# A change to a kernel

A Trainium2 kernel in raw Bass. Each change is traced through the code before it is run; then its result is given, and at the end why.

## The inputs

The reference program's inputs, by name, type and shape:

~~~text
x: float32 [4, 512, 512]
fside_BxSx1_0: float32 [4, 512, 1]
cond_2048: float32 [4, 512]
L1_cond_ada_w: float32 [512, 3072]
L1_cond_ada_b: float32 [3072]
L1_cond_qkv_w: float32 [512, 6144]
L1_cond_qkv_b: float32 [6144]
L1_cond_out_w: float32 [2048, 512]
L1_cond_out_b: float32 [512]
L1_cond_ffn_w1: float32 [512, 2048]
L1_cond_ffn_b1: float32 [2048]
L1_cond_ffn_w2: float32 [2048, 512]
L1_cond_ffn_b2: float32 [512]
~~~

## The kernel

This version passes the check below. Parts that the changes do not touch are left out, as marked.

~~~python
from contextlib import ExitStack
import numpy as np
import concourse.bass as bass
from concourse import mybir
F32 = mybir.dt.float32
F32R = mybir.dt.float32r
I32 = mybir.dt.int32
U16 = mybir.dt.uint16
BF16 = mybir.dt.bfloat16
F16 = mybir.dt.float16
ALU = mybir.AluOpType
ACT = mybir.ActivationFunctionType
AX = mybir.AxisListType
P = 128
B, T, D = 4, 512, 512
H, DH = 16, 128
F = 2048
KTOP = 5120
EPS = 1e-6
SCALE = DH ** -0.5
C = D // P
NT = T // P
KC = F // P
HALF = 1024
QUAD = 4
NHALF = 48
NQKV = 24
NUNIT = 12
STEPS = 32
LEVEL = 16
NCOUNT = T * T // P // 2
# ... lines 32 to 37 stand in the diff
_at = 0
for _name, _n in (("bq", H), ("bk", H), ("bv", H), ("ob", C), ("b1", KC), ("b2", C),
                  ("ada_b", 6 * C), ("s", B * NT), ("cond", C * B)):
    COLS[_name] = (_at, _at + _n)
# ... lines 42 to 49 stand in the diff
SLOTS = bisection_slots()
RANK_SLOT = ("mlp_out", 1, 2)
LN1_SLOT = ("mlp_out", 3, 1)
ADA_STEP = 8
def places():
# ... lines 55 to 60 left out
    for unit in range(NUNIT):
        for j in range(2):
            place[unit_half(unit, j)] = (unit % 2, j)
# ... lines 64 to 72 left out
def unit_half(unit, j):
    return 22 + j if unit == 0 else NQKV + 2 * unit + j
PLACE = places()
def block_kernel(nc, x, cond, weights, ada_w, cols, out):
    ctx = ExitStack()
    with ctx:
# ... lines 79 to 91 left out
        xm = new("xm", [P, NT, D], F32)
        adj = new("adj", [P, NT, D], F32)
# ... lines 94 to 96 left out
        xT = new("xT", [P, 2, C, T], F32R)
        wraw = new("wraw", [P, 2, HALF], F32)
        w = new("w", [P, 2, 2, 2 * HALF], F32R)
        qk = new("qk", [P, 2, 2, T], F32R)
        act_at = room(2 * KC * T * 4)
        act = at("act", [P, 2, KC, T], F32R, act_at)
        adaw = at("adaw", [P, C, 6 * D], F32, act_at)
        prob_at = room(NT * T * 4)
        prob = at("prob", [P, NT, T], F32, prob_at)
        xr = at("xr", [P, NT, D], F32, prob_at)
        pt_at = room(2 * NT * T * 4)
        probT = at("probT", [P, 2, NT, T], F32R, pt_at)
        low = at("low", [P, NT * T], F32, pt_at)
        eqm = at("eqm", [P, NT * T], BF16, pt_at + NT * T * 4)
        gtm = at("gtm", [P, NT * T], BF16, pt_at + NT * T * 6)
        v_at = room(2 * 2 * NT * T * 4)
        v = at("v", [P, 2, 2, NT, QUAD * DH], F32R, v_at)
        yT = at("yT", [P, C, T], F32, v_at)
        z = at("z", [P, NT, D], F32, v_at + 8192)
        x2 = at("x2", [P, NT, D], F32, v_at + 16384)
        tmp = at("tmp", [P, 4, T], F32, v_at + 24576)
        tb = new("tb", [P, T], F32)
# ... lines 119 to 125 left out
        before = new("before", [P, P], F16)
        ada = new("ada", [P, 6 * C, B], F32)
        ada1 = new("ada1", [P, 2 * C], F32)
        ada2 = new("ada2", [P, 4 * C], F32)
# ... lines 130 to 137 left out
        meanvar = new("meanvar", [P, NT, 2], F32)
        var = new("var", [P, NT], F32)
        std = new("std", [P, NT], F32)
        rstd = new("rstd", [P, NT], F32)
        newt = new("newt", [P, NT], F32)
# ... lines 143 to 150 left out
        def col(name, i):
            return small[:, COLS[name][0] + i:COLS[name][0] + i + 1]
        bank = [ctx.enter_context(nc.psum_tensor(f"bank{i}", [P, 512], F32)) for i in range(8)]
        def total(step):
            return bank[6 if step < HEAD_STEPS else 3]
        def sem(name):
            return ctx.enter_context(nc.semaphore(name))
        small_in, ada_in, xn_in, tb_in = sem("small_in"), sem("ada_in"), sem("xn_in"), sem("tb_in")
        xr_in = sem("xr_in")
        raw_in = [sem("raw_in0"), sem("raw_in1")]
        ident_zero, consts_ready = sem("ident_zero"), sem("consts_ready")
        w_hi, w_ready = sem("w_hi"), sem("w_ready")
        ada_done = sem("ada_done")
        q_done, k_done, v_done, pv_done = sem("q_done"), sem("k_done"), sem("v_done"), sem("pv_done")
        q_hi, k_hi, v_hi, o_hi = sem("q_hi"), sem("k_hi"), sem("v_hi"), sem("o_hi")
        q_lo, k_lo, v_lo, o_lo = sem("q_lo"), sem("k_lo"), sem("v_lo"), sem("o_lo")
        scores, nbias_ready, exp_done, prob_ready = (sem("scores"), sem("nbias_ready"),
                                                     sem("exp_done"), sem("prob_ready"))
        pt_done, pt_hi, pt_lo = sem("pt_done"), sem("pt_hi"), sem("pt_lo")
        y_done, y_gated, y_back = sem("y_done"), sem("y_gated"), sem("y_back")
        var_ready, std_ready, z_ready = sem("var_ready"), sem("std_ready"), sem("z_ready")
        zt_done, xt_full, xt_hi, xt_lo = sem("zt_done"), sem("xt_full"), sem("xt_hi"), sem("xt_lo")
        f_done, g_done, h_hi, h_lo = sem("f_done"), sem("g_done"), sem("h_hi"), sem("h_lo")
        y2_done, y2_gated, y2_back, out_ready = (sem("y2_done"), sem("y2_gated"), sem("y2_back"),
                                                 sem("out_ready"))
        xmax_ready, xexp_done, adj_ready, diag_done = (sem("xmax_ready"), sem("xexp_done"),
                                                       sem("adj_ready"), sem("diag_done"))
        cand_ready, counted_v, counted_s, total_ready = (sem("cand_ready"), sem("counted_v"),
# ... lines 179 to 185 stand in the diff
        STORE_CREDIT = 16
        Y2_CREDIT = C
        block = ctx.enter_context(nc.Block())
        x_seq = x.rearrange("b (p i) d -> b p (i d)", p=P)
        out_seq = out.rearrange("b (p i) d -> b p (i d)", p=P)
# ... lines 191 to 195 left out
        def w_wait(eng, b, n):
            eng.wait_ge(w_ready, b * NHALF + (n + 1 + W_CREDIT))
        @block.sync
        def _(sp):
            pairs = weights.rearrange("(m s) p n -> m s p n", s=2)
            def load_halves(b, lo, hi):
                with sp.Fori(lo // 2, hi // 2) as m:
                    for slot in range(2):
                        wait_apart(sp, w_ready, b * NHALF + m * 2 + (slot + W_CREDIT - 1))
                        src = pairs[bass.ds(m, 1), slot].rearrange("a p n -> (a p) n")
                        sp.dma_start(wraw[:, slot, :], src).then_inc(raw_in[slot], 16)
            def load_x(b):
                sp.dma_start(rank, seq(x_seq, b)).then_inc(xn_in, 16)
                row = cond[b:b + 1, :] if isinstance(b, int) else cond[bass.ds(b, 1), :]
                sp.dma_start(tb[:, :], row.to_broadcast([P, T])).then_inc(tb_in, 16)
            def load_x_again(b):
                sp.dma_start(xr[:, :, :].rearrange("p i d -> p (i d)"), seq(x_seq, b)).then_inc(xr_in, 16)
            def store(b):
                wait_apart(sp, out_ready, b + 1)
                sp.dma_start(seq(out_seq, b), x2[:, :, :].rearrange("p i d -> p (i d)"))\
# ... lines 216 to 242 left out
        def _(pool):
# ... lines 244 to 248 left out
            nc.gpsimd.affine_select(out=ident[:, :], in_=ident[:, :], compare_op=ALU.not_equal, fill=1.0,
                                    base=0, pattern=[[-1, P]], channel_multiplier=1).then_inc(consts_ready, 1)
            nc.gpsimd.affine_select(out=before[:, :], in_=ones[:, :], compare_op=ALU.is_gt, fill=0.0,
                                    base=0, pattern=[[1, P]], channel_multiplier=-1).then_inc(consts_ready, 1)
            pool.sem_inc(w_ready, W_CREDIT)
            def clear_diagonal(t):
                wait_apart(pool, adj_ready, t + 1)
                nc.gpsimd.affine_select(out=adj[:, :, :], in_=adj[:, :, :], compare_op=ALU.not_equal,
                                        fill=minus_inf, base=0, pattern=[[-1, NT], [1, T]],
                                        channel_multiplier=-NT).then_inc(diag_done, 1)
            def split_lo(b, n):
                region, half = PLACE[n]
                span = slice(half * HALF, (half + 1) * HALF)
                pool.wait_ge(w_hi, b * NHALF + (n + 1))
                nc.gpsimd.tensor_tensor(w[:, region, 1, span], wraw[:, n % 2, :],
                                        w[:, region, 0, span].bitcast(F32), ALU.subtract)\
                    .then_inc(w_ready, 1)
            def add_greater(t):
# ... lines 267 to 269 left out
                nc.gpsimd.tensor_tensor(x_rows, x_rows, gtm[:, :], ALU.add).then_inc(x_gt_ready, 1)
            def sequence(b, last=False):
                for n in range(NHALF):
                    if n == unit_half(NUNIT - 1, 0) and not last:
# ... lines 274 to 283 left out
        def _(act_e):
            def topk_exp(t):
                for i in range(NT):
                    act_e.wait_ge(xmax_ready, t * NT + (i + 1))
                    ins = nc.scalar.activation(adj[:, i, :], adj[:, i, :], ACT.Exp, bias=nxmax[:, i:i + 1],
                                               accum_out=nxsum[:, i:i + 1])
                ins.then_inc(xexp_done, 1)
            def topk_count(t, step):
                src = keys16[:, NCOUNT:, 1] if step < LEVEL else low[:, NCOUNT:]
                act_e.wait_ge(cand_ready, t * STEPS + (step + 1))
# ... lines 294 to 308 stand in the diff
                act_e.wait_ge(freed, count)
                act_e.wait_ge(raw_in[n % 2], b * (16 * NHALF // 2) + 16 * (n // 2 + 1))
                nc.scalar.copy(w[:, region, 0, half * HALF:(half + 1) * HALF], wraw[:, n % 2, :])\
                    .then_inc(w_hi, 1)
            def split_v(b, q, *halves_of_it):
                for j in halves_of_it or (0, 1):
                    if q:
                        split_hi(b, v_half(q, j), v_done, b * H + QUAD * q)
                    else:
                        split_hi(b, v_half(q, j), y2_done, b * C + (Y2_CREDIT - 1))
            def split_qk(b, h):
                if h >= 2:
                    split_hi(b, qk_half(h), k_done, b * H + (h - 1))
                else:
                    split_hi(b, qk_half(h), y2_done, b * C + Y2_CREDIT)
            def split_unit(b, u, *halves_of_it):
                for half in halves_of_it or (0, 1):
                    n = unit_half(u, half)
                    if u == 0:
                        split_hi(b, n, v_done, b * H + H)
# ... lines 329 to 335 stand in the diff
                        split_hi(b, n, y2_done, b * C + (Y2_CREDIT + u - 9))
            def v_part(b, idx):
                act_e.wait_ge(v_done, b * H + (idx + 1))
                if idx == QUAD:
                    act_e.wait_ge(out_stored, b * 16 + STORE_CREDIT)
                bk = bank[4 + idx] if idx < 4 else bank[7]
                nc.scalar.copy(v[:, (idx // 4) % 2, 0, idx % 4, :], bk[:, :]).then_inc(v_hi, 1)
            def qk_part(b, h):
                act_e.wait_ge(q_done, b * H + (h + 1))
                nc.scalar.activation(qk[:, 0, 0, :], bank[4 if h else 1][:, :], ACT.Identity,
                                     bias=col("bq", h))\
                    .then_inc(q_hi, 1)
                act_e.wait_ge(k_done, b * H + (h + 1))
                nc.scalar.activation(qk[:, 1, 0, :], bank[5 if h else 2][:, :], ACT.Identity,
                                     bias=col("bk", h))\
                    .then_inc(k_hi, 1)
            def head(b, h, last):
                for i in range(NT):
                    act_e.wait_ge(nbias_ready, b * (H * NT) + (h * NT + i + 1))
                    nc.scalar.activation(prob[:, i, :], bank[i][:, :], ACT.Exp, bias=nbias[:, i:i + 1],
# ... lines 356 to 362 left out
                for j in range(NT):
                    act_e.wait_ge(pt_done, b * (H * NT) + (h * NT + j + 1))
                    nc.scalar.copy(probT[:, 0, j, :], bank[j][:, :]).then_inc(pt_hi, 1)
# ... lines 366 to 373 left out
                nc.scalar.activation(act[:, 0, h, :], bank[6][:, :], ACT.Identity, bias=col("bv", h))\
                    .then_inc(o_hi, 1)
                refill(b, h, 1)
            def refill(b, h, half):
                if h in (3, 7):
                    split_v(b, h // QUAD + 2, half)
                elif h == 11:
                    split_unit(b, 0, half)
            def sequence(b, last=False):
# ... lines 383 to 391 left out
                def next_count(place):
                    step = SLOTS.get(place)
                    if not last and step is not None and step + 1 < STEPS:
                        topk_count(b + 1, step + 1)
                split_unit(b, 2, 0)
                next_count(("out", 1, 3))
                split_unit(b, 2, 1)
                for u in (2, 3):
                    for r in range(4):
# ... lines 401 to 409 stand in the diff
                    act_e.wait_ge(f_done, b * KC + (f + 1))
                    if f >= 4:
                        act_e.wait_ge(h_lo, b * KC + (f - 3))
                    nc.scalar.activation(tmp[:, f % 4, :], bank[4 + f % 4][:, :], ACT.Gelu,
                                         bias=col("b1", f)).then_inc(g_done, 1)
                    nc.scalar.activation(act[:, 0, f, :], bank[4 + f % 4][:, :], ACT.Gelu,
                                         bias=col("b1", f)).then_inc(h_hi, 1)
# ... lines 417 to 420 left out
                for u in range(4):
                    for r in range(4):
                        next_count(("mlp_out", u, r))
                        if r == 1 and u < 3:
                            split_unit(b, 9 + u, 1)
# ... lines 426 to 436 stand in the diff
                topk_count(0, step)
            split_v(0, 0)
            ln_root(0)
            ln_hi(0, ada1[:, 0:C], ada1[:, C:2 * C])
# ... lines 441 to 444 left out
        def _(dve):
            V = nc.vector
            def count(t, step):
                src = keys16[:, :NCOUNT, 1] if step < LEVEL else low[:, :NCOUNT]
                with nc.allow_low_precision(reason=EXACT):
                    V.tensor_scalar(passed_v, src, cand[:, :], None, op0=ALU.is_ge, op1=ALU.add,
                                    accum_out=cnt_v[:, :]).then_inc(counted_v, 1)
            def start_level(t, step):
                V.memset(cand[:, :], TOP_BIT - 0.5).then_inc(cand_ready, 1)
                dve.drain()
                count(t, step)
            def topk_rowmax(t):
# ... lines 457 to 462 left out
                src = small[:, COLS["s"][0]:COLS["s"][1]].rearrange("p (b i) -> p b i", b=B)
                V.tensor_copy(scur[:, :], src[:, t, :] if isinstance(t, int) else
                              src[:, bass.ds(t, 1), :].rearrange("p a i -> p (a i)"))
            def topk_softmax(t):
                dve.wait_ge(xexp_done, t + 1)
                V.reciprocal(rinv[:, :], nxsum[:, :])
                dve.drain()
                for i in range(NT):
                    V.tensor_scalar(adj[:, i, :], adj[:, i, :], rinv[:, i:i + 1], float(np.float32(T ** -0.5)),
                                    ALU.mult, ALU.mult)
            def topk_adj(t):
                dve.drain()
                dve.wait_ge(tb_in, t * 16 + 16)
                for i in range(NT):
                    ins = V.scalar_tensor_tensor(adj[:, i, :], tb[:, :], scur[:, i:i + 1], adj[:, i, :],
                                                 ALU.mult, ALU.mult)
                ins.then_inc(adj_ready, 1)
            def topk_keys(t, lo, hi):
                if lo == 0:
                    dve.wait_ge(diag_done, t + 1)
                for i in range(lo, hi):
                    part = keys[:, i * T:(i + 1) * T]
                    V.tensor_scalar(flip, part, 31, -(1 << 31), ALU.arith_shift_right, ALU.bitwise_or)
                    dve.drain()
                    V.tensor_tensor(part, part, flip, ALU.bitwise_xor)
                    dve.drain()
# ... lines 489 to 492 left out
            def topk_move(t, step):
                dve.wait_ge(total_ready, t * STEPS + (step + 1))
                bit = TOP_BIT / (1 << step % LEVEL)
                V.tensor_scalar(step_up[:, :], total(step)[:, 0:1], float(KTOP - P * NCOUNT // 2) - 0.5, bit,
                                ALU.is_gt, ALU.mult)
                dve.drain()
                move = V.scalar_tensor_tensor(cand[:, :], step_up[:, :], -bit / 2, cand[:, :], ALU.add, ALU.add)
                if step % LEVEL != LEVEL - 1:
                    move.then_inc(cand_ready, 1)
                dve.drain()
                if step == LEVEL - 1:
                    V.tensor_scalar(low[:, :], keys16[:, :, 1], cand[:, :], float(1 << 17),
                                    ALU.subtract, ALU.mult)
                    dve.drain()
                    V.tensor_tensor(low[:, :], low[:, :], keys16[:, :, 0], ALU.add)
                    dve.drain()
                    start_level(t, step + 1)
                elif step == STEPS - 1:
                    with nc.allow_low_precision(reason=EXACT):
                        V.tensor_scalar(eqm[:, :], low[:, :], cand[:, :], None, op0=ALU.is_equal, op1=ALU.add,
                                        accum_out=n_eq[:, :])
                        V.tensor_scalar(gtm[:, :], low[:, :], cand[:, :], None, op0=ALU.is_gt, op1=ALU.add,
                                        accum_out=n_gt[:, :]).then_inc(ties_counted, 1)
            def topk_mask(t):
                dve.wait_ge(ranks_ready, t + 1)
                V.tensor_scalar(need[:, :], bank[3][:, 0:1], -1.0, float(KTOP), ALU.mult, ALU.add)
                V.tensor_copy(rank0[:, :], bank[3][:, 1:2])
                dve.drain()
                V.tensor_tensor_scan(rank, eqm[:, :], eqm[:, :], rank0[:, :], ALU.add, ALU.max)
                dve.drain()
                V.scalar_tensor_tensor(eqm[:, :], rank, need[:, :], eqm[:, :], ALU.is_le, ALU.mult)
                dve.drain()
                dve.wait_ge(x_gt_ready, t + 1)
                V.tensor_tensor(xm[:, :, :].rearrange("p i d -> p (i d)"),
# ... lines 527 to 559 stand in the diff
                V.tensor_tensor(v[:, (idx // 4) % 2, 1, idx % 4, :], bk[:, :],
                                v[:, (idx // 4) % 2, 0, idx % 4, :].bitcast(F32), ALU.subtract).then_inc(v_lo, 1)
            def biased_lo(dst, src, bias, hi):
                return V.scalar_tensor_tensor(dst, src, bias, hi.bitcast(F32), ALU.add, ALU.subtract)
            def qk_part(b, h):
                dve.wait_ge(q_hi, b * H + (h + 1))
                biased_lo(qk[:, 0, 1, :], bank[4 if h else 1][:, :], col("bq", h), qk[:, 0, 0, :]).then_inc(q_lo, 1)
                dve.wait_ge(k_hi, b * H + (h + 1))
                biased_lo(qk[:, 1, 1, :], bank[5 if h else 2][:, :], col("bk", h), qk[:, 1, 0, :]).then_inc(k_lo, 1)
# ... lines 569 to 582 left out
            def head(b, h, last):
                tile = h * NT
                for i in range(NT + 1):
                    if i < NT:
                        dve.wait_ge(scores, b * (H * NT) + (tile + i + 1))
                        V.reduce_max(rowmax[:, i:i + 1], bank[i][:, :], AX.X)
                    if i:
                        dve.wait_ge(exp_done, b * (H * NT) + (tile + i))
                        V.reciprocal(rinv[:, i - 1:i], rowsum[:, i - 1:i])
                    dve.drain()
                    if i < NT:
                        V.tensor_scalar(nbias[:, i:i + 1], rowmax[:, i:i + 1], -SCALE, None, ALU.mult)\
                            .then_inc(nbias_ready, 1)
                    if i:
                        V.tensor_scalar(prob[:, i - 1, :], prob[:, i - 1, :], rinv[:, i - 1:i], None, ALU.mult)\
# ... lines 598 to 602 left out
                for j in range(NT):
                    dve.wait_ge(pt_hi, b * (H * NT) + (tile + j + 1))
                    V.tensor_tensor(probT[:, 1, j, :], bank[j][:, :], probT[:, 0, j, :].bitcast(F32),
                                    ALU.subtract).then_inc(pt_lo, 1)
                if not last:
                    topk_under_head(b + 1, h)
                if h + QUAD < H:
# ... lines 610 to 618 stand in the diff
                V.tensor_tensor(act[:, 1, f, :], tmp[:, f % 4, :], act[:, 0, f, :].bitcast(F32),
                                ALU.subtract).then_inc(h_lo, 1)
            def sequence(b, last=False):
                src = ada[:, 2 * C:6 * C, b] if isinstance(b, int) else \
                    ada[:, 2 * C:6 * C, bass.ds(b, 1)].rearrange("p c a -> p (c a)")
                V.tensor_copy(ada2[:, :], src)
                for idx in range(3):
                    v_part(b, idx)
                qk_part(b, 0)
                v_part(b, 3)
                for h in range(H):
                    head(b, h, last)
# ... lines 631 to 665 stand in the diff
                for f in range(KC):
                    step_at(("mlp_in", f // 4, f % 4))
                    if f:
                        hidden_lo(b, f - 1)
                hidden_lo(b, KC - 1)
                for u in range(4):
                    for r in range(4):
                        if u and r == 0:
# ... lines 674 to 692 stand in the diff
                V.tensor_copy(ada1[:, :], src)
            topk_rowmax(0)
            topk_softmax(0)
            topk_adj(0)
            topk_keys(0, 0, NT)
# ... lines 698 to 702 left out
            V.tensor_tensor(ada[:, :, :], bank[0][:, 0:6 * C * B].rearrange("p (m b) -> p m b", b=B),
                            ada_b.unsqueeze(2).to_broadcast([P, 6 * C, B]), ALU.add)
            dve.drain()
            for part in (1, 4):
                V.tensor_scalar(ada[:, part * C:(part + 1) * C, :], ada[:, part * C:(part + 1) * C, :],
                                1.0, None, ALU.add)
            dve.drain()
            next_modulation(0)
            topk_mask(0)
            row_stats(xm, 0, 0, D)
            normalise(0, xm, 1)
            modulate_lo(0)
            V.memset(newt[:, :], 0.0).then_inc(o_lo, 1)
# ... lines 716 to 719 left out
        def _(pe):
            def mm3(dst, w_hi_ap, w_lo_ap, x_hi_ap, x_lo_ap, first, last):
                pe.matmul(dst, w_hi_ap, x_hi_ap, start=first, stop=False)
                pe.matmul(dst, w_hi_ap, x_lo_ap, start=False, stop=False)
                return pe.matmul(dst, w_lo_ap, x_hi_ap, start=False, stop=last)
# ... lines 725 to 727 left out
                pe.matmul(total(step)[:, 0:1], ones[:, :], cnt_v[:, :], start=True, stop=False)
                pe.matmul(total(step)[:, 0:1], minus_half[:, :], cnt_s[:, :], start=False, stop=True)\
                    .then_inc(total_ready, 1)
            def take_ranks(t):
                pe.wait_ge(ties_counted, t + 1)
# ... lines 733 to 744 stand in the diff
                return mm3(bk[:, :], xT[:, 0, c, rows], xT[:, 1, c, rows], w[:, 0, 0, part], w[:, 0, 1, part],
                           c == 0, c == C - 1)
            def first_v_tiles(b):
# ... lines 748 to 754 stand in the diff
                            ins.then_inc(v_done, 1)
            def v_tile(b, idx):
                q, m = idx // 4, idx % 4
                if idx >= QUAD:
                    pe.wait_ge(v_lo, b * H + idx)
                for c in range(C):
                    if m == 0 and c % 2 == 0:
                        w_wait(pe, b, v_half(q, c // 2))
                    ins = v_mm(bank[7], m, c)
                ins.then_inc(v_done, 1)
            def qk_proj(b, h):
                w_wait(pe, b, qk_half(h))
                for which, done in ((0, q_done), (1, k_done)):
                    bk = bank[(4 if h else 1) + which]
                    if h == 1:
                        pe.wait_ge(v_lo, b * H + (which + 1))
                    for c in range(C):
                        part = slice((h % 2) * HALF + c * 2 * P + which * P, (h % 2) * HALF + c * 2 * P + which * P + P)
                        ins = mm3(bk[:, :], w[:, 1, 0, part], w[:, 1, 1, part], xT[:, 0, c, :], xT[:, 1, c, :],
                                  c == 0, c == C - 1)
                    ins.then_inc(done, 1)
            def head(b, h, last):
                pe.wait_ge(q_lo, b * H + (h + 1))
                pe.wait_ge(k_lo, b * H + (h + 1))
                for i in range(NT):
                    rows = slice(i * P, (i + 1) * P)
                    mm3(bank[i][:, :], qk[:, 0, 0, rows], qk[:, 0, 1, rows], qk[:, 1, 0, :], qk[:, 1, 1, :],
# ... lines 782 to 788 left out
                if h == H - 1:
                    wide(b, "out", 0, 9, KC - 1, y_done)
                    wide(b, "out", 1, 0, 6, y_done)
                pe.wait_ge(prob_ready, b * (H * NT) + (h * NT + NT))
                for j in range(NT):
                    for i in range(NT):
                        ins = pe.transpose(bank[j][:, i * P:(i + 1) * P], prob[:, i, j * P:(j + 1) * P], ident[:, :])
                    ins.then_inc(pt_done, 1)
                if h + QUAD < H:
                    v_tile(b, h + QUAD)
                elif h < H - 1:
                    wide(b, "out", 0, 3 * (h + QUAD - H), 3 * (h + QUAD - H) + 3, y_done)
                else:
                    wide(b, "out", 1, 6, 8, y_done)
# ... lines 803 to 806 left out
                if 0 <= step < HEAD_STEPS and not last:
                    pe.wait_ge(cand_ready, (b + 1) * STEPS + (step + 2))
                for j in range(NT):
                    pe.wait_ge(pt_lo, b * (H * NT) + (h * NT + j + 1))
                    part = slice(m * P, (m + 1) * P)
# ... lines 812 to 823 stand in the diff
                        w_wait(pe, b, unit_half(unit, kc // 8))
                    if phase == "out" and kc >= KC - 2:
                        pe.wait_ge(o_lo, b * H + (kc + 2))
                    if phase == "mlp_out" and kc == 0:
                        pe.wait_ge(h_hi, b * KC + (KC - 3 + u))
# ... lines 829 to 836 stand in the diff
                if last:
                    return
                if place in SLOTS:
                    take_total(b + 1, SLOTS[place])
                if place == RANK_SLOT:
                    take_ranks(b + 1)
                if place == LN1_SLOT:
# ... lines 844 to 863 stand in the diff
                        if f % 4 == 0 and c % 2 == 0:
                            w_wait(pe, b, unit_half(4 + f // 4, c // 2))
                        ins = mm(f, c)
                    ins.then_inc(f_done, 1)
                    between(b, ("mlp_in", f // 4, f % 4), last)
            def sequence(b, last=False):
                first_v_tiles(b)
                qk_proj(b, 0)
                v_tile(b, 3)
                for h in range(H):
                    head(b, h, last)
                wide(b, "out", 1, 8, 11, y_done)
# ... lines 876 to 891 stand in the diff
                        wide(b, "mlp_out", u, 4 * r, 4 * r + 4, y2_done)
                        if (u, r) == (1, 1):
                            transpose_back(b, 0, y2_gated, y2_back)
                        elif (u, r) == (3, 0):
                            transpose_back(b, 1, y2_gated, y2_back)
# ... lines 897 to 903 stand in the diff
            c0 = COLS["cond"][0]
            for step in range(STEPS):
                take_total(0, step)
                if step == ADA_STEP:
                    pe.wait_ge(small_in, 16)
                    pe.wait_ge(ada_in, 16 * C)
                if step >= ADA_STEP:
                    m = step - ADA_STEP
                    for c in range(C):
                        ins = pe.matmul(bank[0][:, m * B:(m + 1) * B], adaw[:, c, m * P:(m + 1) * P],
                                        small[:, c0 + c * B:c0 + (c + 1) * B], start=c == 0, stop=c == C - 1)
            ins.then_inc(ada_done, 1)
# ... lines 916 to 920 left out
def _half_units(qkv_w, out_w, w1, w2):
# ... lines 922 to 932 left out
    for u in range(4):
        units = (pack(out_w.reshape(KC, P, D)[:, :, u * P:(u + 1) * P]),
                 pack(w1.reshape(C, P, F)[:, :, u * T:(u + 1) * T]),
                 pack(w2.reshape(KC, P, D)[:, :, u * P:(u + 1) * P]))
        for layer, one in enumerate(units):
            for j in range(2):
                halves[unit_half(4 * layer + u, j)] = one[:, j * HALF:(j + 1) * HALF]
    return halves
def kernel(x, fside_BxSx1_0, cond_2048, L1_cond_ada_w, L1_cond_ada_b, L1_cond_qkv_w, L1_cond_qkv_b,
# ... lines 942 to 944 left out
    x, s, cond, ada_w, ada_b, qkv_w, qkv_b, out_w, out_b, w1, b1, w2, b2 = (
# ... lines 946 to 948 left out
    def columns(a):
        return a.reshape(-1, P).T
    cols = np.concatenate([
        columns(qkv_b), columns(out_b), columns(b1), columns(b2), columns(ada_b),
# ... lines 953 to 960 left out
    out = nc.dram_tensor("out", (B, T, D), F32, kind="ExternalOutput").ap()
    block_kernel(nc, *args, out)
    return run_bass_kernel_spmd(nc, [arrays], core_ids=[0]).results[0]["out"]
~~~

## The check

Each version is built for the chip and then run in the instruction-level simulator with its race detector on. The run must end, and the outputs must be finite and agree with the reference within bounds. A version can fail by a data race, a semaphore race, a deadlock, NaN or inf, wrong values, a read of memory that it has not written, or a refusal by the build. The simulator fills memory that was never written with NaN and refuses most reads of bytes that still belong to an earlier tile. The race detector takes semaphore waits and drains, with what follows from them, as order. Queue order serves between TensorE's matmuls and transposes, except in the row-tile case below; on another engine it does not order a compute instruction's write after an earlier compute instruction's read, whatever the distance. It also counts as data races, when nothing orders them, two engines on one PSUM bank and 32-partition quadrant, reads included; two matmuls from different row tiles of one tiling mode into one bank and quadrant; and two Pool instructions in which different Q7 cores both read or both write the same 16 partitions, the cores being counted from each operand's start partition. A wait on an engine's compute instruction covers its earlier compute instructions. Most reads of SBUF or PSUM bytes last written under another tensor's name are refused, padding included.

## Change 1, to the kernel above

~~~diff
--- before.py
+++ after.py
@@ -32,6 +32,9 @@
 EXACT = "counts up to 2048 are exact in float16"
 FIRST_TOTAL = 5
 HEAD_STEPS = H - 1 - FIRST_TOTAL
+ROWS = (slice(0, T // 2), slice(T // 2, T))
+Y_PIECES = C + 1
+LNS = 3
 BANKS = {"out": (7, 4, 5, 6), "mlp_out": (4, 5, 6, 7)}
 TOP_BIT = float(1 << (LEVEL - 1))
 COLS = {}
@@ -42,8 +45,8 @@
     _at += _n
 NCOLS = _at
 def bisection_slots():
-    places = [("out", u, r) for u in range(1, 4) for r in range(4)][3:-1]
-    places += [("mlp_in", u, r) for u in range(4) for r in range(4) if (u or r == 3) and (u == 0 or r)]
+    places = [("out", u, r) for u in range(1, 4) for r in range(4)][3:-3]
+    places += [("mlp_in", u, r) for u in range(4) for r in range(4) if (u or r == 3) and (u < 3 or r)]
     places += [("mlp_out", u, r) for u in range(4) for r in range(4)]
     del places[LEVEL - HEAD_STEPS]
     return {place: HEAD_STEPS + n for n, place in enumerate(places[:STEPS - HEAD_STEPS])}
@@ -179,7 +182,7 @@
                                                          sem("counted_s"), sem("total_ready"))
         ties_counted, ranks_ready, xm_ready = sem("ties_counted"), sem("ranks_ready"), sem("xm_ready")
         x_gt_ready = sem("x_gt_ready")
-        y2_added = sem("y2_added")
+        y_added, y2_added = sem("y_added"), sem("y2_added")
         out_stored = sem("out_stored")
         waits_met = sem("waits_met")
         W_CREDIT = 2
@@ -294,15 +297,15 @@
                 with nc.allow_low_precision(reason=EXACT):
                     nc.scalar.activation(passed_s[:, :], src, ACT.Sign, bias=cand[:, :], scale=-1.0,
                                          accum_out=cnt_s[:, :]).then_inc(counted_s, 1)
-            def ln_root(k):
+            def ln_root(k, lo=0, hi=NT):
                 act_e.wait_ge(var_ready, k + 1)
-                nc.scalar.activation(std[:, :], var[:, :], ACT.Sqrt).then_inc(std_ready, 1)
-            def ln_hi(k, shift, scale1):
+                nc.scalar.activation(std[:, lo:hi], var[:, lo:hi], ACT.Sqrt).then_inc(std_ready, 1)
+            def ln_hi(k, shift, scale1, rows=slice(0, T)):
                 for c in range(C):
                     act_e.wait_ge(zt_done, k * C + (c + 1))
-                    nc.scalar.activation(tmp[:, c, :], bank[c][:, :], ACT.Identity,
+                    nc.scalar.activation(tmp[:, c, rows], bank[c][:, rows], ACT.Identity,
                                          bias=shift[:, c:c + 1], scale=scale1[:, c:c + 1]).then_inc(xt_full, 1)
-                    nc.scalar.activation(xT[:, 0, c, :], bank[c][:, :], ACT.Identity,
+                    nc.scalar.activation(xT[:, 0, c, rows], bank[c][:, rows], ACT.Identity,
                                          bias=shift[:, c:c + 1], scale=scale1[:, c:c + 1]).then_inc(xt_hi, 1)
             def split_hi(b, n, freed, count):
                 region, half = PLACE[n]
@@ -329,7 +332,7 @@
                     elif u == 1:
                         split_hi(b, n, k_done, b * H + H)
                     elif u < 6:
-                        split_hi(b, n, y_done, b * C + (u - 1))
+                        split_hi(b, n, y_done, b * Y_PIECES + (u - 1 if u < 5 else Y_PIECES))
                     elif u < 10:
                         split_hi(b, n, f_done, b * KC + 4 * (u - 5))
                     else:
@@ -401,9 +404,11 @@
                         next_count(("out", u, r))
                         if r % 2 == 0:
                             split_unit(b, u + 1, r // 2)
-                ln_root(b * 2 + 1)
+                ln_root(b * LNS + 1, 0, NT // 2)
+                ln_hi(b * LNS + 1, ada2[:, C:2 * C], ada2[:, 2 * C:3 * C], ROWS[0])
                 split_unit(b, 5, 0)
-                ln_hi(b * 2 + 1, ada2[:, C:2 * C], ada2[:, 2 * C:3 * C])
+                ln_root(b * LNS + 2, NT // 2, NT)
+                ln_hi(b * LNS + 2, ada2[:, C:2 * C], ada2[:, 2 * C:3 * C], ROWS[1])
                 split_unit(b, 5, 1)
                 for f in range(KC):
                     next_count(("mlp_in", f // 4, f % 4))
@@ -426,11 +431,11 @@
                         elif r == 3 and u < 2:
                             split_unit(b, 10 + u, 0)
                             if u == 1 and not last:
-                                ln_root(b * 2 + 2)
+                                ln_root(b * LNS + LNS)
                         elif not last and (u, r) in ((2, 3), (3, 1)):
                             split_v(b + 1, 0, u - 2)
                 if not last:
-                    ln_hi(b * 2 + 2, ada1[:, 0:C], ada1[:, C:2 * C])
+                    ln_hi(b * LNS + LNS, ada1[:, 0:C], ada1[:, C:2 * C])
             act_e.wait_ge(small_in, 16)
             topk_exp(0)
             for step in range(STEPS):
@@ -527,33 +532,33 @@
                                 xr[:, :, :].rearrange("p i d -> p (i d)"), eqm[:, :], ALU.add)\
                     .then_inc(xm_ready, 1)
                 dve.drain()
-            def row_stats(src, part, lo, hi):
-                for i in range(NT):
+            def row_stats(src, part, lo, hi, tiles=range(NT)):
+                for i in tiles:
                     V.bn_stats(stats[:, i, part, :], src[:, i, lo:hi])
-            def normalise(k, src, parts):
-                dve.drain()
-                for i in range(NT):
+            def normalise(k, src, parts, lo=0, hi=NT):
+                dve.drain()
+                for i in range(lo, hi):
                     V.bn_aggr(meanvar[:, i, :], stats[:, i, 0:parts, :].rearrange("p a s -> p (a s)"))
                 dve.drain()
-                V.tensor_scalar(var[:, :], meanvar[:, :, 1], EPS, None, ALU.add).then_inc(var_ready, 1)
+                V.tensor_scalar(var[:, lo:hi], meanvar[:, lo:hi, 1], EPS, None, ALU.add).then_inc(var_ready, 1)
                 dve.wait_ge(std_ready, k + 1)
-                V.reciprocal(rstd[:, :], std[:, :])
-                dve.drain()
-                V.tensor_tensor(newt[:, :], rstd[:, :], rstd[:, :], ALU.mult)
-                dve.drain()
-                V.scalar_tensor_tensor(newt[:, :], newt[:, :], -0.5, var[:, :], ALU.mult, ALU.mult)
-                dve.drain()
-                V.scalar_tensor_tensor(rstd[:, :], newt[:, :], 1.5, rstd[:, :], ALU.add, ALU.mult)
-                dve.drain()
-                for i in range(NT):
+                V.reciprocal(rstd[:, lo:hi], std[:, lo:hi])
+                dve.drain()
+                V.tensor_tensor(newt[:, lo:hi], rstd[:, lo:hi], rstd[:, lo:hi], ALU.mult)
+                dve.drain()
+                V.scalar_tensor_tensor(newt[:, lo:hi], newt[:, lo:hi], -0.5, var[:, lo:hi], ALU.mult, ALU.mult)
+                dve.drain()
+                V.scalar_tensor_tensor(rstd[:, lo:hi], newt[:, lo:hi], 1.5, rstd[:, lo:hi], ALU.add, ALU.mult)
+                dve.drain()
+                for i in range(lo, hi):
                     V.tensor_scalar(z[:, i, :], src[:, i, :], meanvar[:, i, 0:1], rstd[:, i:i + 1],
                                     ALU.subtract, ALU.mult).then_inc(z_ready, 1)
-            def modulate_lo(k):
+            def modulate_lo(k, rows=slice(0, T)):
                 for c in range(C):
                     dve.wait_ge(xt_full, k * C + (c + 1))
                     dve.wait_ge(xt_hi, k * C + (c + 1))
-                    V.tensor_tensor(xT[:, 1, c, :], tmp[:, c, :], xT[:, 0, c, :].bitcast(F32), ALU.subtract)\
-                        .then_inc(xt_lo, 1)
+                    V.tensor_tensor(xT[:, 1, c, rows], tmp[:, c, rows], xT[:, 0, c, rows].bitcast(F32),
+                                    ALU.subtract).then_inc(xt_lo, 1)
             def v_part(b, idx):
                 dve.wait_ge(v_hi, b * H + (idx + 1))
                 bk = bank[4 + idx] if idx < 4 else bank[7]
@@ -610,9 +615,8 @@
                     v_part(b, h + QUAD)
                 dve.wait_ge(o_hi, b * H + (h + 1))
                 biased_lo(act[:, 1, h, :], bank[6][:, :], col("bv", h), act[:, 0, h, :]).then_inc(o_lo, 1)
-            def gate(done, gated, b, u, bias, gates, banks):
-                dve.wait_ge(done, b * C + (u + 1 + (Y2_CREDIT if done is y2_done else 0)))
-                V.tensor_scalar(yT[:, u, :], bank[banks[u]][:, :], col(bias, u), gates[:, u:u + 1],
+            def gate(gated, u, bias, gates, banks, rows=slice(0, T)):
+                V.tensor_scalar(yT[:, u, rows], bank[banks[u]][:, rows], col(bias, u), gates[:, u:u + 1],
                                 ALU.add, ALU.mult).then_inc(gated, 1)
             def hidden_lo(b, f):
                 dve.wait_ge(h_hi, b * KC + (f + 1))
@@ -631,35 +635,49 @@
                 def step_at(place):
                     if not last and place in SLOTS:
                         topk_step(b + 1, SLOTS[place])
-                def attn_gate(u):
-                    gate(y_done, y_gated, b, u, "ob", ada2[:, 0:C], BANKS["out"])
+                def attn_gate(u, half=0):
+                    dve.wait_ge(y_done, b * Y_PIECES + (u + 1 + half))
+                    gate(y_gated, u, "ob", ada2[:, 0:C], BANKS["out"], ROWS[half] if u == C - 1 else slice(0, T))
                 def mlp_gate(u):
-                    gate(y2_done, y2_gated, b, u, "b2", ada2[:, 3 * C:4 * C], BANKS["mlp_out"])
-                def add_back(back, base, u):
-                    dve.wait_ge(back, b * C + (u + 1))
+                    dve.wait_ge(y2_done, b * C + (u + 1 + Y2_CREDIT))
+                    gate(y2_gated, u, "b2", ada2[:, 3 * C:4 * C], BANKS["mlp_out"])
+                def add_back(u, base, lo=0, hi=NT):
                     part = slice(u * P, (u + 1) * P)
-                    return V.tensor_tensor(x2[:, :, part], base[:, :, part],
-                                           bank[u][:, :].rearrange("p (i j) -> p i j", i=NT), ALU.add)
+                    return V.tensor_tensor(x2[:, lo:hi, part], base[:, lo:hi, part],
+                                           bank[u][:, lo * P:hi * P].rearrange("p (i j) -> p i j", i=hi - lo),
+                                           ALU.add)
+                def attn_add(u, half=0):
+                    dve.wait_ge(y_back, b * Y_PIECES + (u + 1 + half))
+                    if u < C - 1:
+                        return add_back(u, xm)
+                    return add_back(u, xm, half * NT // 2, (half + 1) * NT // 2)
+                def mlp_add(u):
+                    dve.wait_ge(y2_back, b * C + (u + 1))
+                    return add_back(u, x2)
                 attn_gate(0)
                 step_at(("out", 1, 3))
                 attn_gate(1)
-                for u in (2, 3):
-                    for r in range(4):
-                        if u == 3 and r == 0:
-                            attn_gate(2)
-                        step_at(("out", u, r))
-                        if u == 2 and r == 1:
-                            add_back(y_back, xm, 0)
-                        if r == 2:
-                            add_back(y_back, xm, u - 1)
-                attn_gate(3)
+                for r in range(4):
+                    step_at(("out", 2, r))
+                    if r in (1, 2):
+                        attn_add(r - 1)
+                attn_gate(2)
+                step_at(("out", 3, 0))
+                attn_add(2)
                 dve.drain()
                 row_stats(x2, 0, 0, 3 * P)
-                add_back(y_back, xm, 3)
-                dve.drain()
-                row_stats(x2, 1, 3 * P, D)
-                normalise(b * 2 + 1, x2, 2)
-                modulate_lo(b * 2 + 1)
+                attn_gate(3, 0)
+                attn_add(3, 0)
+                dve.drain()
+                row_stats(x2, 1, 3 * P, D, range(0, NT // 2))
+                normalise(b * LNS + 1, x2, 2, 0, NT // 2)
+                attn_gate(3, 1)
+                attn_add(3, 1).then_inc(y_added, 1)
+                dve.drain()
+                row_stats(x2, 1, 3 * P, D, range(NT // 2, NT))
+                modulate_lo(b * LNS + 1, ROWS[0])
+                normalise(b * LNS + 2, x2, 2, NT // 2, NT)
+                modulate_lo(b * LNS + 2, ROWS[1])
                 V.tensor_tensor(x2[:, :, :].rearrange("p i d -> p (i d)"),
                                 x2[:, :, :].rearrange("p i d -> p (i d)"),
                                 xm[:, :, :].rearrange("p i d -> p (i d)"), ALU.add)
@@ -674,19 +692,19 @@
                             mlp_gate(u - 1)
                         step_at(("mlp_out", u, r))
                         if (u, r) == (1, 2):
-                            add_back(y2_back, x2, 0)
+                            mlp_add(0)
                         if u == 3 and r == 0:
-                            add_back(y2_back, x2, 1)
-                            add_back(y2_back, x2, 2).then_inc(y2_added, 1)
+                            mlp_add(1)
+                            mlp_add(2).then_inc(y2_added, 1)
                         if not last and ("mlp_out", u, r) == RANK_SLOT:
                             topk_mask(b + 1)
                             next_modulation(b + 1)
                             row_stats(xm, 0, 0, D)
-                            normalise(b * 2 + 2, xm, 1)
+                            normalise(b * LNS + LNS, xm, 1)
                 if not last:
-                    modulate_lo(b * 2 + 2)
+                    modulate_lo(b * LNS + LNS)
                 mlp_gate(3)
-                add_back(y2_back, x2, 3).then_inc(out_ready, 1)
+                mlp_add(3).then_inc(out_ready, 1)
             def next_modulation(t):
                 src = ada[:, 0:2 * C, t] if isinstance(t, int) else \
                     ada[:, 0:2 * C, bass.ds(t, 1)].rearrange("p c a -> p (c a)")
@@ -733,12 +751,12 @@
                 pe.matmul(bank[3][:, 0:1], ones[:, :], n_gt[:, :], start=True, stop=True)
                 pe.matmul(bank[3][:, 1:2], before[:, :], n_eq[:, :], start=True, stop=True)\
                     .then_inc(ranks_ready, 1)
-            def transpose_z(k):
-                for i in range(NT):
+            def transpose_z(k, tiles=range(NT), chunks=range(C)):
+                for i in tiles:
                     pe.wait_ge(z_ready, k * NT + (i + 1))
-                    for c in range(C):
+                    for c in chunks:
                         ins = pe.transpose(bank[c][:, i * P:(i + 1) * P], z[:, i, c * P:(c + 1) * P], ident[:, :])
-                        if i == NT - 1:
+                        if i == tiles[-1]:
                             ins.then_inc(zt_done, 1)
             def v_mm(bk, m, c):
                 part, rows = slice(c * T, (c + 1) * T), slice(m * P, (m + 1) * P)
@@ -748,7 +766,7 @@
                 for c in range(C):
                     if c % 2 == 0:
                         w_wait(pe, b, v_half(0, c // 2))
-                    pe.wait_ge(xt_lo, b * (2 * C) + (c + 1))
+                    pe.wait_ge(xt_lo, b * (LNS * C) + (c + 1))
                     for m in range(NT - 1):
                         ins = v_mm(bank[4 + m], m, c)
                         if c == C - 1:
@@ -812,12 +830,13 @@
                     ins = mm3(bank[6][:, :], v[:, q % 2, 0, j, part], v[:, q % 2, 1, j, part],
                               probT[:, 0, j, :], probT[:, 1, j, :], j == 0, j == NT - 1)
                 ins.then_inc(pv_done, 1)
-            def transpose_back(b, u, gated, back):
-                pe.wait_ge(gated, b * C + (u + 1))
-                for i in range(NT):
+            def transpose_back(b, u, gated, back, tiles=range(NT), half=0):
+                per = Y_PIECES if gated is y_gated else C
+                pe.wait_ge(gated, b * per + (u + 1 + half))
+                for i in tiles:
                     ins = pe.transpose(bank[u][:, i * P:(i + 1) * P], yT[:, u, i * P:(i + 1) * P], ident[:, :])
                 ins.then_inc(back, 1)
-            def wide(b, phase, u, lo, hi, done):
+            def wide(b, phase, u, lo, hi, done, rows=slice(0, T)):
                 unit = (0 if phase == "out" else 8) + u
                 for kc in range(lo, hi):
                     if kc % 8 == 0:
@@ -829,8 +848,8 @@
                     if phase == "mlp_out" and u == 0 and (kc % 4 == 0 or kc == KC - 1):
                         pe.wait_ge(h_lo, b * KC + (KC if kc == KC - 1 else min(kc + 4, KC - 1)))
                     part = slice(kc * P, (kc + 1) * P)
-                    ins = mm3(bank[BANKS[phase][u]][:, :], w[:, unit % 2, 0, part], w[:, unit % 2, 1, part],
-                              act[:, 0, kc, :], act[:, 1, kc, :], kc == 0, kc == KC - 1)
+                    ins = mm3(bank[BANKS[phase][u]][:, rows], w[:, unit % 2, 0, part], w[:, unit % 2, 1, part],
+                              act[:, 0, kc, rows], act[:, 1, kc, rows], kc == 0, kc == KC - 1)
                     if kc == KC - 1:
                         ins.then_inc(done, 1)
             def between(b, place, last):
@@ -844,20 +863,23 @@
                     pe.wait_ge(y2_added, b + 1)
                     transpose_z(b * 2 + 2)
             def mlp_in(b, last):
-                def mm(f, c):
+                def mm(f, c, rows=slice(0, T)):
                     unit = 4 + f // 4
                     part = slice(c * T + (f % 4) * P, c * T + (f % 4 + 1) * P)
-                    return mm3(bank[4 + f % 4][:, :], w[:, unit % 2, 0, part], w[:, unit % 2, 1, part],
-                               xT[:, 0, c, :], xT[:, 1, c, :], c == 0, c == C - 1)
-                for c in range(C):
-                    if c % 2 == 0:
-                        w_wait(pe, b, unit_half(4, c // 2))
-                    pe.wait_ge(xt_lo, b * (2 * C) + (C + c + 1))
-                    for f in range(4):
-                        ins = mm(f, c)
-                        if c == C - 1:
-                            ins.then_inc(f_done, 1)
-                    between(b, ("mlp_in", 0, c), last)
+                    return mm3(bank[4 + f % 4][:, rows], w[:, unit % 2, 0, part], w[:, unit % 2, 1, part],
+                               xT[:, 0, c, rows], xT[:, 1, c, rows], c == 0, c == C - 1)
+                for half in range(2):
+                    if half:
+                        transpose_z(b * 2 + 1, range(NT // 2, NT))
+                    for c in range(C):
+                        if c % 2 == 0:
+                            w_wait(pe, b, unit_half(4, c // 2))
+                        pe.wait_ge(xt_lo, b * (LNS * C) + ((half + 1) * C + c + 1))
+                        for f in range(4):
+                            ins = mm(f, c, ROWS[half])
+                            if half and c == C - 1:
+                                ins.then_inc(f_done, 1)
+                between(b, ("mlp_in", 0, 3), last)
                 for f in range(4, KC):
                     pe.wait_ge(h_hi, b * KC + (f - 3))
                     for c in range(C):
@@ -876,16 +898,22 @@
                 wide(b, "out", 0, KC - 1, KC, y_done)
                 wide(b, "out", 1, 11, KC, y_done)
                 between(b, ("out", 1, 3), last)
-                for u in (2, 3):
-                    for r in range(4):
-                        wide(b, "out", u, 4 * r, 4 * r + 4, y_done)
-                        if u == 2 and r == 0:
-                            transpose_back(b, 0, y_gated, y_back)
-                        if r == 1:
-                            transpose_back(b, u - 1, y_gated, y_back)
-                        between(b, ("out", u, r), last)
-                transpose_back(b, 3, y_gated, y_back)
-                transpose_z(b * 2 + 1)
+                for r in range(4):
+                    wide(b, "out", 2, 4 * r, 4 * r + 4, y_done)
+                    if r < 2:
+                        transpose_back(b, r, y_gated, y_back)
+                    between(b, ("out", 2, r), last)
+                wide(b, "out", 3, 0, 8, y_done, ROWS[0])
+                transpose_back(b, 2, y_gated, y_back)
+                between(b, ("out", 3, 0), last)
+                wide(b, "out", 3, 8, KC, y_done, ROWS[0])
+                wide(b, "out", 3, 0, 4, y_done, ROWS[1])
+                transpose_back(b, 3, y_gated, y_back, range(0, NT // 2))
+                wide(b, "out", 3, 4, KC, y_done, ROWS[1])
+                transpose_z(b * 2 + 1, range(0, NT // 2), range(0, C - 1))
+                transpose_back(b, 3, y_gated, y_back, range(NT // 2, NT), 1)
+                pe.wait_ge(y_added, b + 1)
+                transpose_z(b * 2 + 1, range(0, NT // 2), range(C - 1, C))
                 mlp_in(b, last)
                 for u in range(4):
                     for r in range(4):
@@ -897,7 +925,7 @@
                             transpose_back(b, 2, y2_gated, y2_back)
                         between(b, ("mlp_out", u, r), last)
                 if not last:
-                    pe.wait_ge(xt_lo, b * (2 * C) + 3 * C)
+                    pe.wait_ge(xt_lo, b * (LNS * C) + (LNS + 1) * C)
                 transpose_back(b, 3, y2_gated, y2_back)
             pe.sem_inc(y2_done, Y2_CREDIT)
             pe.wait_ge(consts_ready, 3)
~~~

### Trace

1. The hunks in order.
- Constants: `ROWS` halves the 512 token columns, `Y_PIECES = C + 1` = 5, `LNS = 3`.
- `bisection_slots`: the "out" places become `[3:-3]`, and the mlp_in filter changes.
- Semaphore: `y_added` is new.
- ACT: `ln_root` takes tile bounds over `std`/`var`. `ln_hi` takes a column half over `bank[c]`, `tmp` and `xT`.
- ACT: unit 2 to 5 refills count `y_done` by 5. LN indices are 3b+1, 3b+2, 3b+3.
- DVE: `row_stats`, `normalise` and `modulate_lo` take parts. `gate` loses its wait and gains columns. `attn_gate`, `attn_add`, `mlp_gate` and `mlp_add` carry the waits. The unit-3 gate and add run in two halves.
- PE: `transpose_z` takes tiles and chunks. The `xt_lo` waits scale by LNS·C = 12. `transpose_back` takes tiles and a half. `wide` takes columns. mlp_in's first four chunks run in two halves. The attention-out unit 3 is two column groups in `bank[6]`.

2. Slots. HEAD_STEPS = 16 − 1 − 5 = 10. The "out" places are (1,3), (2,0..3), (3,0), which is 6. The mlp_in places are (0,3), four of u=1, four of u=2 and three of u=3, which is 12. With 16 of mlp_out the list has 34. `del places[6]` removes ("mlp_in",0,3). The 22 steps kept are 6 + 11 + 5, the last at ("mlp_out",1,0), before `RANK_SLOT` at (1,2). PE still calls `between` at ("out",3,0), and DVE calls `step_at(("out", 3, 0))`. ACT's walk meets the same places, its extra ones being absent from `SLOTS`. The slots agree.

3. Could the LN counters disagree? `zt_done` gets 4 for the first LN, 3+1 for half 0 and 4 for half 1, so 12 per batch. `ln_hi` waits `k * C + (c + 1)` with k = 3b+1, that is 12b+5 to 12b+8, then 12b+9 to 12b+12. `z_ready` still gets 8 per batch (4, then 2+2). `transpose_z(b * 2 + 1, ...)` waits 8b+4+i+1, so tile 0 needs 8b+5 and tile 3 needs 8b+8. That is why its k stays on 2. `var_ready` and `std_ready` rise by 3 per batch, matching `k + 1`. `xt_lo` waits 12b+5 to 12b+8 for half 0 and 12b+9 to 12b+12 for half 1; the tail waits 12b+16, which is k = 3b+3. All agree.

4. `y_done`: `wide` increments at `kc == KC - 1`, once each for units 0, 1, 2 and once for each half of unit 3, giving 5. Unit 5 reuses unit 3's region and waits 5b+5. Unit 4 reuses unit 2's and waits 5b+3. `y_gated` and `y_back` also get 5. The waits u+1+half run 1, 2, 3, 4, 5. Sound.

5. Is there a cycle of waits? Half 0's LN on DVE needs `std_ready`. ACT gives that in `ln_root` once its unit-4 refills are issued, and those need `y_done` 5b+3 only. PE then waits `y_added`, which needs `attn_add(3, 1)`, which needs `transpose_back(..., 1)`. That precedes the `y_added` wait on PE, and on DVE it follows only `normalise`. ACT's `split_unit(b, 5, 0)` follows `ln_hi` of half 0, and PE reaches mlp_in half 0 without unit 5. No cycle appears.

6. Splitting a bank into two accumulation groups raises the question of `start=True` clearing the first. In `wide(b, "out", 3, ...)`, columns 0:256 run kc 0 to 15 wholly before columns 256:512 start. The Trainium skill's PSUM page says `first_mm` clears bits and not data, so the finished half keeps its sums. In mlp_in, half 1 begins only after half 0's c = 3 in all four banks. The values survive.

7. What does DVE do while the second group runs? `BANKS["out"]` is (7, 4, 5, 6), so unit 3 is `bank[6]` for both halves. PE's order is:
   `wide(b, "out", 3, 8, KC, y_done, ROWS[0])`
   `wide(b, "out", 3, 0, 4, y_done, ROWS[1])`
   `transpose_back(b, 3, y_gated, y_back, range(0, NT // 2))`
   The first call's kc = 15 matmul raises `y_done` to 5b+4. DVE's `attn_gate(3, 0)` waits `b * Y_PIECES + (3 + 1 + 0)` = 5b+4, then reads `bank[6][:, 0:256]` on all 128 partitions. PE meanwhile issues twelve matmuls (kc 0 to 3, three each) writing `bank[6][:, 256:512]` on all 128 partitions.

8. Could any wait hold those twelve back? Inside `wide` at kc = 0 the only wait for this phase is `w_wait(pe, b, unit_half(3, 0))`. It was already met when columns 0:256 ran kc = 0, and it does not depend on the gate. The `o_lo` wait applies from kc = 14. The `h_hi` and `h_lo` waits are for mlp_out. PE first waits on `y_gated` 5b+4 in `transpose_back`, after the twelve. In the other direction, DVE's read waits only for columns 0:256 to finish. So neither side is ordered with the other.

9. Do disjoint columns save it? The PSUM page says a collision goes by bank × 32-partition quadrant: TensorE writing against VectorE reading at disjoint columns of one bank raises `PSUM_COLLISION`. The check counts this pair as a data race. The later kc 4 to 15 matmuls of `ROWS[1]` are safe, since they follow the `y_gated` wait. The exposed window is exactly kc 0 to 3.

10. Remaining places. `bank[3]`: `transpose_back` of half 1 waits `y_gated` 5b+5, which DVE issues after `attn_add(3, 0)`'s read, so that is ordered. Transposing z chunk 3 into `bank[3]` waits `y_added`. Banks 0 to 2 take z tiles after `z_ready`, which follows `attn_add(0..2)` on DVE. The half-1 `transpose_z` in mlp_in comes after the `xt_lo` waits for all four chunks, and those follow ACT's reads of banks 0 to 3. mlp_in's writes to `bank[6]` follow `y_added`, hence `attn_gate(3, 1)`. Space does not grow, and the new operand slices keep 4-byte elements.

11. Weighing: the counters, slots and wait graph hold. The unordered pair in steps 7 to 9 occurs in every batch, the first included, and depends on no hidden line: the waits of `wide` are all printed. Wrong values are not expected ahead of it. The forecast is a data race, a PSUM bank conflict on `bank[6]` between `attn_gate(3, 0)` and the first `ROWS[1]` matmuls.

Verdict before the run: it fails with a data race (chance of passing: 4 in 100).

### Result

The version failed with a data race.

~~~text
PsumBankConflict: PSUM bank conflict (core 0): DVE READ(bank6) and the earlier PE WRITE(bank6) both use PSUM bank 6, partitions 0-31, and nothing orders them: the earlier instruction is PE instruction #1642 and engine DVE is only synchronized with PE instructions through #1630.
Prior Instruction I-7480 :  PE Matmult out=[dt.float32@bank6_set+256:[[512, 128], [1, 256]]] in=[dt.float32r@act_55_set+1792:[[16384, 128], [1, 256]], dt.float32r@w_53_set+6528:[[8192, 128], [1, 128]]] start_tensor_calc=False stop_tensor_calc=False tile_size=(128, 128) tile_position=(0, 0) 
Current Instruction I-4011 : DVE TensorScalarPtr wait:S[y_done]>=R[DVE_tmp_4008] out=[dt.float32@yT_64_set+1536:[[2048, 128], [1, 256]]] in=[dt.float32@bank6_set:[[512, 128], [1, 256]], dt.float32@small_70_set+51:[[128, 128], [1, 1]], dt.float32@ada2_77_set+3:[[16, 128], [1, 1]]] op0=AluOpType.add reverse0=False op1=AluOpType.mult reverse1=False apply_transpose=False is_tensor_scalar_addr=False is_scalar_tensor_tensor=False is_tensor_tensor_scan=False negate_second_output=False  update:S[y_gated]++1
~~~

## Trying a fix

Steps 7 to 9 found this fault. PE #1642 writes `bank6_set+256` with weights at 6528 = 6144 + 384: kc 3, low half, the last of twelve matmuls after #1630. DVE I-4011 is `attn_gate(3, 0)`, synchronized only through #1630. The matmuls must wait for `y_gated`.

~~~diff
--- before.py
+++ after.py
@@ -908,7 +908,6 @@
                 between(b, ("out", 3, 0), last)
                 wide(b, "out", 3, 8, KC, y_done, ROWS[0])
-                wide(b, "out", 3, 0, 4, y_done, ROWS[1])
                 transpose_back(b, 3, y_gated, y_back, range(0, NT // 2))
-                wide(b, "out", 3, 4, KC, y_done, ROWS[1])
+                wide(b, "out", 3, 0, KC, y_done, ROWS[1])
                 transpose_z(b * 2 + 1, range(0, NT // 2), range(0, C - 1))
                 transpose_back(b, 3, y_gated, y_back, range(NT // 2, NT), 1)
~~~

PE now meets `y_gated` 5b+4 before any `ROWS[1]` matmul, so the read of `bank[6]` by `attn_gate(3, 0)` comes first. That gate needs only earlier PE work: `y_done` 5b+4, the total at ("out", 3, 0) and `y_back` 5b+3; no cycle arises. Increments and their counts, and space, stay as they were. The half-1 transposes into `bank[3]` still wait for 5b+5. The remaining risk is a second fault that this one hid, perhaps in left-out lines. Chance of passing: 86 in 100.

The patched version passed the check.

The pass confirms that waiting for `y_gated` ends the conflict; the patched version was not run on a chip. That the gate needs only the waits named rested partly on `topk_step`, whose lines are left out; the pass rules out a deadlock there in the simulator. The patch cures the fault and keeps the two column groups and all counts. It gives up the overlap of the gate's read with the twelve matmuls. "The matmuls must wait for `y_gated`" is too strong, since a bank whose readers are done would also do. No other place to mend shows.

## Why change 1 failed

The deciding rule, in the check and the Trainium skill's PSUM page, is that two engines may not use one bank and quadrant unordered, disjoint columns included. In the passing kernel unit 3 ran at full width and its single gate followed all of its matmuls.

A chip is exposed too: the PSUM page measured the error and mostly wrong data for colliding reads. This kernel was not run on one.

The trace in hindsight. The forecast was right. Steps 7 to 9 decided it. Step 5 has two false statements, neither touching the verdict. "those need `y_done` 5b+3 only": `split_hi` also waits on `raw_in`. "on DVE it follows only `normalise`": `attn_gate(3, 1)` also stands between, and waits for `y_done` 5b+5. The slot list (34 places, 22 used), the counts of 12 per batch and 5 per batch, and the bit-clearing argument recount correctly. The patched version keeps those counters, slots and mlp_in's split groups, and its wait graph differs only in the earlier `y_gated` wait, so its pass settles them for the simulator. Unit 3's two groups still share `bank[6]` there, so the pass bears out that part of step 6 as well.

To carry over. When a matmul's output is split by columns so that another engine can read the first part early, check that the second part's matmuls go to a different PSUM bank or are each ordered before or after that read, because disjoint columns of one bank and quadrant still collide.
